# A change to a kernel

A Trainium2 kernel in Tile for eight cores. Each change is traced through the code before it is run; then its result is given, and at the end why.

## The inputs

From the reference program:

~~~python
kernel_name = 'mk_conv_seq_d1_conv_nchw256_r2_31b3e3'
_drawn_inputs = setup_float32
def setup_float32(seed: int=0):
    np.random.seed(seed)
    _w = jnp.asarray
    def _rec_inputs():
        import jax
        import jax.numpy as jnp
        _gk = jax.random.key(0)
        x = 7.22e-05 + 1 * jax.random.normal(jax.random.fold_in(_gk, 1), (8, 128, 32, 32), jnp.float32)
        return x
    x = _rec_inputs()
    def _L0_conv_setup():
        import jax, jax.numpy as jnp
        import numpy as np
        BN_EPS = 1e-05
        key = jax.random.key(0)
        ks = jax.random.split(key, 8)
        B, C, H, W = (8, 128, 32, 32)
        Ci = 64
        s_in = 1.0 / np.sqrt(C)
        s_int = 1.0 / np.sqrt(Ci)
        return {'x': jax.random.normal(ks[0], (B, C, H, W), jnp.float32), 'w_g': jax.random.normal(ks[1], (Ci, C), jnp.float32) * s_in, 'b_g': jnp.zeros((Ci,), jnp.float32), 'w_theta': jax.random.normal(ks[2], (Ci, C), jnp.float32) * s_in, 'b_theta': jnp.zeros((Ci,), jnp.float32), 'w_phi': jax.random.normal(ks[3], (Ci, C), jnp.float32) * s_in, 'b_phi': jnp.zeros((Ci,), jnp.float32), 'w_out': jax.random.normal(ks[4], (C, Ci), jnp.float32) * s_int, 'b_out': jnp.zeros((C,), jnp.float32), 'bn_gamma': jnp.ones((C,), jnp.float32), 'bn_beta': jnp.zeros((C,), jnp.float32), 'bn_mean': jnp.zeros((C,), jnp.float32), 'bn_var': jnp.ones((C,), jnp.float32)}
    _L0_conv_all = _L0_conv_setup()
    _L0_conv_in = {k: v for k, v in _L0_conv_all.items() if k in ('w_g', 'b_g', 'w_theta', 'b_theta', 'w_phi', 'b_phi', 'w_out', 'b_out', 'bn_gamma', 'bn_beta', 'bn_mean', 'bn_var')}
    del _L0_conv_all
    return {'x': x, 'L0_conv_w_g': _L0_conv_in['w_g'], 'L0_conv_b_g': _L0_conv_in['b_g'], 'L0_conv_w_theta': _L0_conv_in['w_theta'], 'L0_conv_b_theta': _L0_conv_in['b_theta'], 'L0_conv_w_phi': _L0_conv_in['w_phi'], 'L0_conv_b_phi': _L0_conv_in['b_phi'], 'L0_conv_w_out': _L0_conv_in['w_out'], 'L0_conv_b_out': _L0_conv_in['b_out'], 'L0_conv_bn_gamma': _L0_conv_in['bn_gamma'], 'L0_conv_bn_beta': _L0_conv_in['bn_beta'], 'L0_conv_bn_mean': _L0_conv_in['bn_mean'], 'L0_conv_bn_var': _L0_conv_in['bn_var']}
def setup_float32(seed=0):
    import zlib
    import numpy as np
    out = dict(_drawn_inputs(seed))
    spreads = {'L0_conv_b_g': (0.0, 0.1),
     'L0_conv_b_theta': (0.0, 0.1),
     'L0_conv_b_phi': (0.0, 0.1),
     'L0_conv_b_out': (0.0, 0.1),
     'L0_conv_bn_gamma': (1.0, 0.2),
     'L0_conv_bn_beta': (0.0, 0.1),
     'L0_conv_bn_mean': (0.0, 0.1),
     'L0_conv_bn_var': (1.0, 0.2)}
    factors = {}
    for name, (base, spread) in spreads.items():
        noise = np.random.default_rng([zlib.crc32(name.encode()), seed]).standard_normal(out[name].shape)
        drawn = base * np.exp(spread * noise) if base else spread * noise
        out[name] = jnp.asarray(drawn.astype(out[name].dtype))
    for name, factor in factors.items():
        out[name] = (out[name] * factor).astype(out[name].dtype)
    return out
def setup_inputs():
    return {k: jnp.asarray(v).astype(jnp.bfloat16) for k, v in setup_float32(0).items()}
~~~

## The kernel

This version passes the check below.

~~~python
import concourse.bass as bass
import concourse.tile as tile
from concourse import masks, mybir
from concourse.libnrt import get_dma_mask_from_physical, logical_to_physical_core_id
from concourse.libnrt import CoreAddress
F32 = mybir.dt.float32
BF16 = mybir.dt.bfloat16
ACT = mybir.ActivationFunctionType
ALU = mybir.AluOpType
ET = mybir.EngineType
N = 1024
NB = 8
PIECES = [(0, 256), (256, 256), (512, 256), (768, 256)]
SENDS = [(0, 256), (256, 256), (512, 128), (640, 128), (768, 128), (896, 128)]
SHIFT = 60.0
R_LO, R_HI = 2.0 ** -60, 2.0 ** 80
C_LO, C_HI = 2.0 ** -15, 2.0 ** 15
def input_shard_spec():
    return {"x": (("core_a", "core_b", "hbm"), None, None, None)}
def _rank0_route(arm):
    base = arm.logical - arm.logical % 8
    me = arm.pa.phys
    phys = logical_to_physical_core_id(base % 128, arm.node_id_4)
    dst = CoreAddress.from_physical(phys)
    return dict(pid=dst.pnc, routing_id=dst.rid, dma_engine_mask=get_dma_mask_from_physical(me, phys))
def kernel(tc, ins, outs):
    nc = tc.nc
    out = outs[0]
    p = "L0_conv_"
    col = lambda name: ins[p + name][:].rearrange("(p o) -> p o", o=1)
    with (
        tc.sbuf_pool(name="const", bufs=1) as cp,
        tc.sbuf_pool(name="work", bufs=2) as wp,
        tc.psum_pool(name="ps", bufs=1) as pp,
    ):
        warm = cp.tile([128, 512], BF16, name="warm")
        nc.vector.memset(warm[:], 0.0)
        wth = cp.tile([128, 128], BF16, name="wth")
        wph = cp.tile([128, 128], BF16, name="wph")
        wg = cp.tile([128, 128], BF16, name="wg")
        wout = cp.tile([128, 64], BF16, name="wout")
        x = cp.tile([128, N], BF16, name="x")
        bth = cp.tile([128, 1], BF16, name="bth")
        bg = cp.tile([128, 1], BF16, name="bg")
        vecs = {k: cp.tile([128, 1], BF16, name="v_" + k) for k in ("b_out", "bn_gamma", "bn_beta", "bn_mean", "bn_var")}
        xin = ins["x"][0].rearrange("c h w -> c (h w)")
        nc.sync.dma_start(out=wth[0:64, :], in_=ins[p + "w_theta"][:, :])
        nc.sync.dma_start(out=wph[0:64, :], in_=ins[p + "w_phi"][:, :])
        for lo, hi in ((0, 128), (128, 512), (512, N)):
            nc.sync.dma_start(out=x[:, lo:hi], in_=xin[:, lo:hi])
        nc.sync.dma_start(out=wout[:], in_=ins[p + "w_out"][:, :])
        nc.vector.memset(bth[64:128, :], 0.0)
        nc.vector.memset(wg[64:128, :], 0.0)
        nc.gpsimd.dma_start(out=bth[0:64, :], in_=col("b_theta"))
        nc.gpsimd.dma_start(out=wg[0:64, :], in_=ins[p + "w_g"][:, :])
        nc.vector.memset(bg[64:128, :], 0.0)
        nc.gpsimd.dma_start(out=bg[0:64, :], in_=col("b_g"))
        for k in ("bn_var", "bn_gamma", "bn_mean", "b_out", "bn_beta"):
            nc.sync.dma_start(out=vecs[k][:], in_=col(k))
        for w in (wth, wph):
            nc.vector.memset(w[64:128, :], 0.0)
        wos = [cp.tile([128, 128], BF16, name=f"wos{h}") for h in range(2)]
        single = [cp.tile([128, 128], BF16, name=f"single{h}") for h in range(4)]
        wsc = cp.tile([128, 128], BF16, name="wsc")
        nc.vector.memset(wsc[:, 64:128], 0.0)
        for half_used in wos[1:] + single:
            nc.vector.memset(half_used[:], 0.0)
        ident = cp.tile([128, 128], BF16, name="ident")
        masks.make_identity(nc, ident[:])
        half = cp.tile([128, 1], F32, name="half")
        nc.gpsimd.memset(half[:], -0.5)
        gq = cp.tile([128, NB, 65], BF16, name="gq")
        ones = cp.tile([128, 1], BF16, name="ones")
        nc.gpsimd.memset(ones[:], 1.0)
        every = [[cp.tile([128, 4, w], BF16, name=f"every{i}_{h}") for h in range(2)] for i, (lo, w) in enumerate(PIECES)]
        mine = [cp.tile([128, w], BF16, name=f"mine{i}") for i, (lo, w) in enumerate(PIECES)]
        inv = cp.tile([128, 1], F32, name="inv")
        order = cp.tile([128, 1], BF16, name="order")
        e0 = cp.tile([128, 1], F32, name="e0")
        e = cp.tile([128, 1], F32, name="e")
        xe = cp.tile([128, N], F32, name="xe")
        a = cp.tile([128, 128], BF16, name="a")
        t = cp.tile([128, N], BF16, name="t")
        wgu = cp.tile([128, 65], BF16, name="wgu")
        rall = cp.tile([128, NB], F32, name="rall")
        okw = cp.tile([128, 2 * NB], F32, name="okw")
        okc = cp.tile([128, NB], F32, name="okc")
        okp = cp.tile([128, 1], BF16, name="okp")
        cnt = cp.tile([1, 1], F32, name="cnt")
        cnts = cp.tile([1, NB, 1], F32, name="cnts")
        total = cp.tile([1, 1], mybir.dt.int32, name="total")
        ps = {}
        zns = [cp.tile([128, 128], BF16, name=f"zn{h}") for h in range(2)]
        prs = [cp.tile([128, NB, 128], BF16, name=f"p{i}") for i in range(NB)]
        ys = [cp.tile([128, 128], BF16, name=f"y{i}") for i in range(NB)]
        def heat(name, *widths):
            d = pp.tile([128, max(widths)], F32, name=f"heat_{name}", tag="A")
            for w in widths:
                nc.tensor.matmul(d[:, 0:w], warm[:, 0:128], warm[:, 0:w], start=True, stop=True)
        def t_mm(lo, hi, tag):
            t_ps = pp.tile([128, hi - lo], F32, name=f"t_ps{lo}", tag=tag)
            nc.tensor.matmul(t_ps[:], a[:], x[:, lo:hi], start=True, stop=True)
            return t_ps
        def gather_g(tag):
            ps["g"] = pp.tile([128, NB, 128], F32, name="g_ps", tag=tag)
            for m in range(NB):
                nc.tensor.matmul(ps["g"][:, m, 0:65], x[:, m * 128:(m + 1) * 128], wgu[:], start=True, stop=True)
        def shift_mm(tag):
            ps["e"] = pp.tile([128, 1], F32, name="e_ps", tag=tag)
            nc.tensor.matmul(ps["e"][:], wos[0][:], bg[:], start=True, stop=True)
        def score_mm(i, lo, hi, tag=None):
            if tag:
                ps["s%d" % i] = pp.tile([128, NB, 128], F32, name=f"s{i}", tag=tag)
            for m in range(lo, hi):
                nc.tensor.matmul(ps["s%d" % i][:, m, :], x[:, m * 128:(m + 1) * 128], t[:, i * 128:(i + 1) * 128], start=True, stop=True)
        def expo(i, lo=0, hi=NB):
            nc.scalar.activation(prs[i][:, lo:hi, :], ps["s%d" % i][:, lo:hi, :], ACT.Exp, bias=-SHIFT)
        def value_mm(i, tag, a, n, lo=0, hi=NB):
            if tag:
                ps["z%d" % a] = pp.tile([128, n, 65], F32, name=f"z{a}", tag=tag)
            for m in range(lo, hi):
                nc.tensor.matmul(ps["z%d" % a][:, i - a, :], prs[i][:, m, :], gq[:, m, 0:65], start=(m == 0), stop=(m == NB - 1))
        def recip(i, n):
            nc.vector.reciprocal(rall[:, i:i + n], ps["z%d" % i][:, :, 64])
        def normalise(i, zn, n, off=0):
            z = ps["z%d" % i]
            if n == 2:
                nc.vector.tensor_tensor(zn[:].rearrange("p (a b) -> p a b", a=2), z[:, :, 0:64], rall[:, i:i + 2].rearrange("p (a b) -> p a b", b=1).to_broadcast([128, 2, 64]), ALU.mult)
            else:
                nc.vector.tensor_tensor(zn[:, off:off + 64], z[:, 0, 0:64], rall[:, i:i + 1].to_broadcast([128, 64]), ALU.mult)
        def flip(i, zn, tag):
            ps[i] = pp.tile([128, 128], F32, name=f"y_ps{i}", tag=tag)
            nc.tensor.matmul(ps[i][:], zn[:], ident[:], start=True, stop=True)
        def project(i, y, n, tag):
            ps["o%d" % i] = pp.tile([128, 128 * n], F32, name=f"o{i}", tag=tag)
            for h in range(n):
                nc.tensor.matmul(ps["o%d" % i][:, 128 * h:128 * h + 128], wos[h][:], y[:], start=True, stop=True)
        def emit(a, i, src, w):
            lo = i * 128
            k, off = divmod(lo, 256)
            nc.vector.tensor_tensor(mine[k][:, off:off + w], ps["o%d" % a][:, src:src + w], xe[:, lo:lo + w], ALU.add)
        def add_x(eng, k):
            lo = k * 256
            if eng is nc.gpsimd:
                eng.tensor_tensor(xe[:, lo:lo + 256], x[:, lo:lo + 256], e[:].to_broadcast([128, 256]), ALU.add)
            else:
                eng.tensor_scalar(xe[:, lo:lo + 256], x[:, lo:lo + 256], e[:], None, ALU.add)
        with tc.manual_schedule(engines={ET.PE, ET.Activation, ET.DVE, ET.Pool}):
            nc.gpsimd.tensor_scalar(inv[:], vecs["bn_var"][:], 1e-5, None, ALU.add)
            nc.gpsimd.tensor_tensor(inv[:], inv[:], half[:], ALU.pow)
            nc.gpsimd.tensor_tensor(inv[:], inv[:], vecs["bn_gamma"][:], ALU.mult)
            nc.gpsimd.tensor_scalar(wsc[:, 0:64], wout[:], inv[:], None, ALU.mult)
            nc.gpsimd.tensor_tensor(e0[:], vecs["b_out"][:], vecs["bn_mean"][:], ALU.subtract)
            nc.gpsimd.tensor_tensor(e0[:], e0[:], inv[:], ALU.mult)
            nc.gpsimd.tensor_tensor(e0[:], e0[:], vecs["bn_beta"][:], ALU.add)
            heat("load", *([512] * 5), 128)
            for h, (tag, copy) in enumerate((("ot", nc.vector.tensor_copy), ("z", nc.scalar.copy))):
                a_ps = pp.tile([128, 64], F32, name=f"a_ps{h}", tag=tag)
                nc.tensor.matmul(a_ps[:], wth[:], wph[:, 64 * h:64 * h + 64], start=True, stop=True)
                copy(a[:, 64 * h:64 * h + 64], a_ps[:])
            heat("fold", 512)
            for h, (tag, copy) in enumerate((("C", nc.vector.tensor_copy), ("z", nc.scalar.copy))):
                t0 = t_mm(64 * h, 64 * h + 64, tag)
                copy(t[:, 64 * h:64 * h + 64], t0[:])
            t1 = t_mm(128, 256, "ot")
            nc.scalar.copy(t[:, 128:256], t1[:])
            t2 = t_mm(256, 512, "B")
            nc.vector.tensor_copy(t[:, 256:512], t2[:])
            s0 = [pp.tile([128, 4, 128], F32, name=f"s0_{h}", tag=tag) for h, tag in enumerate(("z", "ot"))]
            for h in range(2):
                for m in range(4 * h, 4 * h + 4):
                    nc.tensor.matmul(s0[h][:, m - 4 * h, :], x[:, m * 128:(m + 1) * 128], t[:, 0:128], start=True, stop=True)
                nc.scalar.activation(prs[0][:, 4 * h:4 * h + 4, :], s0[h][:], ACT.Exp, bias=-SHIFT)
                if h == 0:
                    u_ps = pp.tile([128, 1], F32, name="u_ps", tag="A")
                    nc.tensor.matmul(u_ps[:], wph[:], bth[:], start=True, stop=True)
                    nc.vector.tensor_copy(wgu[:, 64:65], u_ps[:])
                    wgT_ps = pp.tile([128, 64], F32, name="wgT_ps", tag="C")
                    nc.tensor.matmul(wgT_ps[:], wg[:], ident[:, 0:64], start=True, stop=True)
                    nc.vector.tensor_copy(wgu[:, 0:64], wgT_ps[:])
            score_mm(1, 0, 2, "A")
            gather_g("B")
            score_mm(1, 2, NB)
            nc.scalar.activation(gq[:, :, 64], ps["g"][:, :, 64], ACT.Exp)
            ps["t3"] = t_mm(512, 1024, "z")
            nc.vector.tensor_tensor(gq[:, :, 0:64], ps["g"][:, :, 0:64], gq[:, :, 64:65].to_broadcast([128, NB, 64]), ALU.mult)
            expo(1)
            score_mm(2, 0, 4, "C")
            flip("wos", wsc, "ot")
            score_mm(2, 4, NB)
            nc.vector.tensor_copy(wos[0][:], ps["wos"][:])
            nc.vector.tensor_copy(t[:, 512:768], ps["t3"][:, 0:256])
            score_mm(3, 0, 4, "B")
            nc.gpsimd.tensor_copy(wos[1][64:128, :], wos[0][0:64, :])
            score_mm(3, 4, NB)
            expo(2)
            shift_mm("A")
            nc.vector.tensor_copy(t[:, 768:1024], ps["t3"][:, 256:512])
            value_mm(0, "ot", 0, 2)
            value_mm(1, None, 0, 2)
            nc.vector.tensor_tensor(e[:], ps["e"][:], e0[:], ALU.add)
            score_mm(4, 0, 4, "A")
            recip(0, 2)
            score_mm(5, 0, 4, "C")
            add_x(nc.vector, 2)
            score_mm(4, 4, NB)
            normalise(0, zns[0], 2)
            value_mm(2, "z", 2, 2)
            add_x(nc.vector, 1)
            add_x(nc.gpsimd, 0)
            flip(0, zns[0], "ot")
            nc.vector.tensor_copy(ys[0][:], ps[0][:])
            expo(3)
            value_mm(3, None, 2, 2)
            expo(4)
            recip(2, 2)
            normalise(2, zns[1], 2)
            score_mm(5, 4, NB)
            add_x(nc.gpsimd, 3)
            project(0, ys[0], 2, "ot")
            score_mm(7, 0, 4, "B")
            emit(0, 0, 0, 256)
            expo(5)
            score_mm(6, 0, 4, "A")
            flip(2, zns[1], "z")
            score_mm(6, 4, NB)
            value_mm(4, "ot", 4, 1)
            nc.vector.tensor_copy(ys[2][:], ps[2][:])
            project(2, ys[2], 2, "z")
            recip(4, 1)
            emit(2, 2, 0, 256)
            normalise(4, single[0], 1)
            value_mm(5, "C", 5, 1)
            recip(5, 1)
            normalise(5, single[1], 1)
            score_mm(7, 4, NB)
            expo(6)
            flip(4, single[0], "ot")
            nc.vector.tensor_copy(ys[4][:], ps[4][:])
            value_mm(6, "z", 6, 1)
            expo(7, 0, 4)
            flip(5, single[1], "A")
            recip(6, 1)
            project(4, ys[4], 1, "C")
            nc.vector.tensor_copy(ys[5][:], ps[5][:])
            expo(7, 4, NB)
            value_mm(7, "ot", 7, 1, 0, 4)
            normalise(6, single[2], 1)
            project(5, ys[5], 1, "A")
            emit(4, 4, 0, 128)
            value_mm(7, None, 7, 1, 4, NB)
            flip(6, single[2], "B")
            emit(5, 5, 0, 128)
            recip(7, 1)
            nc.scalar.copy(ys[6][:], ps[6][:])
            normalise(7, single[3], 1)
            project(6, ys[6], 1, "A")
            flip(7, single[3], "C")
            emit(6, 6, 0, 128)
            nc.scalar.copy(ys[7][:], ps[7][:])
            project(7, ys[7], 1, "ot")
            emit(7, 7, 0, 128)
            nc.gpsimd.tensor_scalar(okw[:, NB:2 * NB], gq[:, :, 64], C_LO, None, ALU.is_ge)
            nc.gpsimd.tensor_scalar(okc[:], gq[:, :, 64], C_HI, None, ALU.is_le)
            nc.gpsimd.tensor_tensor(okw[:, NB:2 * NB], okw[:, NB:2 * NB], okc[:], ALU.mult)
            nc.vector.tensor_scalar(okw[:, 0:NB], rall[:], R_LO, None, ALU.is_ge)
            nc.vector.scalar_tensor_tensor(okw[:, 0:NB], rall[:], R_HI, okw[:, 0:NB], ALU.is_le, ALU.mult)
            with nc.allow_low_precision(reason="holds only 0 and 1"):
                nc.vector.tensor_reduce(okp[:], okw[:], mybir.AxisListType.X, ALU.min)
            cnt_ps = pp.tile([1, 1], F32, name="cnt_ps", tag="z")
            nc.tensor.matmul(cnt_ps[:], okp[:], ones[:], start=True, stop=True)
            nc.vector.tensor_copy(cnt[:], cnt_ps[:])
        groups = [list(range(8))]
        flat = out.rearrange("b c h w -> c b (h w)")
        with tc.collective(replica_groups=groups, shared_outs=[ev[:] for pair in every for ev in pair] + [cnts[:]], sems=2 * len(PIECES) + 1) as cc:
            for arm in tc.SwitchCoreId([ET.Pool, ET.SP], n=128):
                rank = arm.logical % 8
                route = _rank0_route(arm)
                with tc.manual_schedule(engines={ET.Pool}):
                    for lo, w in SENDS if rank else ():
                        k, h = divmod(lo, 256)
                        for _ in range((0, 1, 0, 0)[k] + (rank >= 4) * (k < 3)):
                            nc.gpsimd.tensor_copy(order[:], mine[k][:, h:h + 1])
                        cc.remote_dma(every[k][rank // 4][:, rank % 4, h:h + w], mine[k][:, h:h + w], remote_sem=cc.sems[2 * k + rank // 4], **route)
                if rank == 0:
                    cc.wait_entry_barrier(synchronizes=[])
                    with tc.manual_schedule(engines={ET.SP}):
                        own = lambda k: nc.sync.dma_start(out=flat[:, 0, 256 * k:256 * k + 256], in_=mine[k][:])
                        own(0)
                        for k, (lo, w) in enumerate(PIECES):
                            for h, first in enumerate((1, 0)):
                                inc = 0
                                for r in range(4 * h + first, 4 * h + 4):
                                    src = logical_to_physical_core_id((arm.logical - rank + r) % 128, arm.node_id_4)
                                    inc += get_dma_mask_from_physical(src, arm.pa.phys).bit_count()
                                cc.wait_inc(cc.sems[2 * k + h], inc * sum(lo <= at < lo + w for at, _ in SENDS), acquire=[every[k][h][:]])
                                nc.sync.dma_start(out=flat[:, 4 * h + first:4 * h + 4, lo:lo + w], in_=every[k][h][:, first:4, :])
                                if h == (k == 2) and k < 3:
                                    own(k + 1)
            got = cc.remote_dma_broadcast_einops(cnts[:], cnt[:], remote_sem=cc.sems[-1], repeat="R p f -> S p R f")
            cc.wait_inc(cc.sems[-1], got, acquire=[cnts[:]])
        with nc.allow_low_precision(reason="holds only whole numbers up to 1024"):
            nc.vector.tensor_reduce(total[:], cnts[:].rearrange("p r f -> p (r f)"), mybir.AxisListType.X, ALU.add)
        good = nc.values_load(total[:], skip_runtime_bounds_check_because="only compared with a constant")
        with tc.If(good < 128 * NB, preferred_fallthrough_block=False):
            mx = cp.tile([128, NB], F32, name="mx")
            minef = cp.tile([128, N], BF16, name="minef")
            everyf = cp.tile([128, NB, N], BF16, name="everyf")
            uf = cp.tile([128, 1], F32, name="uf")
            nc.vector.tensor_copy(uf[:], wgu[:, 64:65])
            g2 = cp.tile([128, 128], BF16, name="g2")
            g2_ps = pp.tile([128, 128], F32, name="g2_ps", tag="z")
            nc.tensor.matmul(g2_ps[:], wg[:], wos[0][:], start=True, stop=True)
            nc.vector.tensor_copy(g2[:], g2_ps[:])
            gp = cp.tile([128, NB, 129], BF16, name="gp")
            nc.gpsimd.memset(gp[:, :, 128:129], 1.0)
            for h in range(2):
                t_ps = t_mm(512 * h, 512 * h + 512, "z")
                nc.vector.tensor_scalar(t[:, 512 * h:512 * h + 512], t_ps[:], uf[:], None, ALU.add)
                g_ps = pp.tile([128, 4, 128], F32, name=f"fg{h}", tag="ot")
                for k in range(4):
                    m = 4 * h + k
                    nc.tensor.matmul(g_ps[:, k, :], x[:, m * 128:(m + 1) * 128], g2[:], start=True, stop=True)
                nc.vector.tensor_copy(gp[:, 4 * h:4 * h + 4, 0:128], g_ps[:])
            for i in range(NB):
                lo = i * 128
                s = pp.tile([128, N], F32, name=f"fs{i}", tag="AB"[i % 2])
                for h in range(0, N, 512):
                    nc.tensor.matmul(s[:, h:h + 512], t[:, lo:lo + 128], x[:, h:h + 512], start=True, stop=True)
                nc.vector.tensor_reduce(mx[:, i:i + 1], s[:], mybir.AxisListType.X, ALU.max, negate=True)
                pf = wp.tile([128, N], BF16, name=f"fp{i}", tag="fp")
                nc.scalar.activation(pf[:], s[:], ACT.Exp, bias=mx[:, i:i + 1])
                pt_ps = pp.tile([128, NB, 128], BF16, name=f"fpt_ps{i}", tag="C")
                for m in range(NB):
                    nc.tensor.transpose(pt_ps[:, m, :], pf[:, m * 128:(m + 1) * 128], ident[:])
                pt = wp.tile([128, NB, 128], BF16, name=f"fpt{i}", tag="fpt")
                nc.vector.tensor_copy(pt[:], pt_ps[:])
                z = pp.tile([128, 129], F32, name=f"fz{i}", tag="z")
                for m in range(NB):
                    nc.tensor.matmul(z[:], pt[:, m, :], gp[:, m, :], start=(m == 0), stop=(m == NB - 1))
                nc.vector.reciprocal(rall[:, i:i + 1], z[:, 128:129])
                zn = wp.tile([128, 128], BF16, name=f"fzn{i}", tag="fzn")
                nc.vector.tensor_scalar(zn[:], z[:, 0:128], rall[:, i:i + 1], None, ALU.mult)
                o = pp.tile([128, 128], F32, name=f"fo{i}", tag="ot")
                nc.tensor.matmul(o[:], zn[:], ident[:], start=True, stop=True)
                nc.vector.tensor_tensor(minef[:, lo:lo + 128], o[:], xe[:, lo:lo + 128], ALU.add)
            with tc.collective(replica_groups=groups, shared_outs=[everyf[:]], sems=1) as cf:
                inc = cf.remote_dma_broadcast_einops(everyf[:], minef[:], remote_sem=cf.sems[0], repeat="R p f -> S p R f")
                cf.wait_inc(cf.sems[0], inc, acquire=[everyf[:]])
            nc.sync.dma_start(out=flat[:, :, :], in_=everyf[:])
~~~

## The check

Each version is built for the chip and then run in the instruction-level simulator with its race detector on. The run must end, and the outputs must be finite and agree with the reference within bounds. A version can fail by a data race, a semaphore race, a deadlock, NaN or inf, wrong values, a read of memory that it has not written, or a refusal by the build. The simulator fills memory that was never written with NaN and refuses most reads of bytes that still belong to an earlier tile. Tile gives a tile its slot at its first write; tiles of one tag take their slots in the order in which the code first writes them, while other ready work may be reordered; a deadlock over slots is found when the kernel is built.

## Change 1, to the kernel above

~~~diff
--- before.py
+++ after.py
@@ -75,6 +75,7 @@
         every = [[cp.tile([128, 4, w], BF16, name=f"every{i}_{h}") for h in range(2)] for i, (lo, w) in enumerate(PIECES)]
         mine = [cp.tile([128, w], BF16, name=f"mine{i}") for i, (lo, w) in enumerate(PIECES)]
         inv = cp.tile([128, 1], F32, name="inv")
+        seen = cp.tile([1, 1], F32, name="seen")
         order = cp.tile([128, 1], BF16, name="order")
         e0 = cp.tile([128, 1], F32, name="e0")
         e = cp.tile([128, 1], F32, name="e")
@@ -210,6 +211,7 @@
             add_x(nc.gpsimd, 0)
             flip(0, zns[0], "ot")
             nc.vector.tensor_copy(ys[0][:], ps[0][:])
+            nc.vector.tensor_copy(seen[:], xe[0:1, 768:769])
             expo(3)
             value_mm(3, None, 2, 2)
             expo(4)
~~~

### Trace

1. Hunk 1 adds `seen = cp.tile([1, 1], F32, name="seen")` to the bufs=1 SBUF pool `const`, under its own tag, between `inv` and `order`. Hunk 2 adds `nc.vector.tensor_copy(seen[:], xe[0:1, 768:769])` on the Vector queue, between the copy of `ps[0]` into `ys[0]` and `expo(3)`. It reads partition 0, column 768 of `xe` and writes `seen`. No PSUM bank, no semaphore of the collectives and no PSUM pool tag is touched.

2. Hunk 1: is the tile legal, and is there room? It holds one fp32 value on one partition. The Trainium skill's SBUF page gives about 208 KiB usable per partition; the growth is one small padded slot, so no sum is needed. The name `seen` does not occur elsewhere, so no tag is shared and no slot is waited for. Closed by the unique name and bufs=1.

3. Hunk 2, legality: source and destination are both SBUF, fp32, shape [1, 1], starting at partition 0. Column 768 is byte 3072 of the `xe` row, a multiple of 4. Column 768 is below N = 1024, so the access lies inside the tile. The operands are legal for the Vector engine.

4. Hunk 2, who writes column 768 before this read? `xe` is created by `xe = cp.tile([128, N], F32, name="xe")`; no memset and no DMA fills it. Its only writer is `add_x`, with `lo = k * 256` and a width of 256. The calls in code order are:
   - `add_x(nc.vector, 2)` writes 512 to 767.
   - `add_x(nc.vector, 1)` writes 256 to 511.
   - `add_x(nc.gpsimd, 0)` writes 0 to 255.
   - the new copy reads column 768.
   - `add_x(nc.gpsimd, 3)` writes 768 to 1023, after `expo(4)`, `recip(2, 2)` and `normalise(2, zns[1], 2)`.

   The boundary is exact: piece 2 ends at 767, and 768 is the first column of piece 3. At the point of the copy three of the four pieces have writers, and the element read is in the fourth.

5. Could the Pool write run first anyway? The block is `tc.manual_schedule(engines={ET.PE, ET.Activation, ET.DVE, ET.Pool})`, so these queues keep the order of the code. The dependency between the copy and `add_x(nc.gpsimd, 3)` is derived from the traced accesses: the read comes first in the code, the write second, so the generated edge makes Pool wait for the Vector read (write after read). Nothing makes the Vector read wait for the later Pool write. The copy therefore sees the bytes before their first write on every schedule.

6. Is that a race instead? The two accesses are ordered by the edge in step 5, read before write, so no unordered pair remains. The earlier `xe` writers cover other columns.

7. Could the added edge close a cycle? Pool's `add_x(nc.gpsimd, 3)` waits for the Vector copy. That copy follows `nc.vector.tensor_copy(ys[0][:], ps[0][:])`, which needs `flip(0, zns[0], "ot")`, which needs `normalise(0, ...)`. None of these needs piece 3 of `xe`; its first user is `emit(6, 6, 0, 128)`, with lo = 768, much later. No cycle.

8. Neighbours on the Vector queue: the preceding copy writes `ys[0]` and the next Vector instruction is `recip(2, 2)`, which writes `rall`. Neither shares bytes with `seen`. The copy has a single SBUF input, so the Trainium skill's hang condition for two SBUF inputs starting in different quadrants does not name it as the first instruction.

9. Do the bytes hold something else that is finite? `xe` is in a pool with bufs=1 under a tag of its own and no pool in the code is released before it, so no earlier write into that column is printed. The simulator fills such memory with NaN. `seen` has no reader, so the value reaches neither `mine`, `cnt` nor an output; wrong output values do not follow. The fault is the read itself.

10. Weighing: one fault is found, certain on every schedule: the Vector copy reads `xe[0:1, 768:769]` before `add_x(nc.gpsimd, 3)`, the only writer of that column. A NaN in `seen` would be a consequence of the same read. No build rule, race or deadlock stands before it. The forecast is a failure by a read of memory that was never written.

Verdict before the run: it reads memory that it has not written, or goes out of bounds (chance of passing: 4 in 100).

### Result

The version read memory that it had not written, or went out of bounds.

~~~text
concourse.bass_interp.WorkerFailure: Worker process crashed during simulation: 1 (exit code 1), 2 (exit code 1), 3 (exit code 1), 4 (exit code 1), 5 (exit code 1), 6 (exit code 1), 7 (exit code 1), 8 (exit code 1)
Worker 1 raised RuntimeError: Attempt to read data for sbuf tensor xe_176 (id: 47) accessed memory that's uninitialized
(The other workers' errors are in this exception's `raised`, and on stderr.)
~~~

## Trying a fix

Step 4 of the trace found this fault. The message's `xe_176` is the tile `xe`, and the uninitialized read is `xe[0:1, 768:769]` in the added copy. The repair must put that copy after `add_x(nc.gpsimd, 3)`, the line that writes column 768.

~~~diff
--- before.py
+++ after.py
@@ -212,5 +212,4 @@
             flip(0, zns[0], "ot")
             nc.vector.tensor_copy(ys[0][:], ps[0][:])
-            nc.vector.tensor_copy(seen[:], xe[0:1, 768:769])
             expo(3)
             value_mm(3, None, 2, 2)
@@ -220,4 +219,5 @@
             score_mm(5, 4, NB)
             add_x(nc.gpsimd, 3)
+            nc.vector.tensor_copy(seen[:], xe[0:1, 768:769])
             project(0, ys[0], 2, "ot")
             score_mm(7, 0, 4, "B")
~~~

The copy now follows the only writer of column 768, so the traced read after write makes Vector wait for Pool. That Pool instruction needs only `x` and `e`, and `e` is written by an earlier Vector instruction, so no cycle forms. `seen` has no other user, and the copy takes no PSUM slot and changes no count of the collectives. A second fault behind the first is unlikely, since everything else is the passing kernel. Chance of passing: 96 in 100.

The patched version passed the check.

The run confirms that the copy passes once it stands behind `add_x(nc.gpsimd, 3)`; the patched version was not run on a chip. The patch cures the fault: `seen` now receives a written value. It gives up the copy's place ahead of `expo(3)`, and Vector now waits there for Pool before `emit(0, 0, 0, 256)`. Directly behind that `emit` would be another place for the copy.

## Why change 1 failed

The rule comes from the check's text: memory that was never written may as a rule not be read. Tile derives a dependency from the order of the code, so a write placed later waits for the read and cannot supply it. Before the change the first read of column 768 was in `emit(6, 6, 0, 128)`, behind its writer, and that order protected it.

On a chip (not run) the copy would put stale bytes into `seen`. Nothing in the code reads `seen`, so the output would not change: only the checker objects.

The trace in hindsight. The forecast was right. Steps 4 and 5 decided it and hold: the writer of the column stands behind the copy, and the dependency makes the Pool write wait for the read, never the reverse. Step 7's "its first user is `emit(6, 6, 0, 128)`" holds: 6 * 128 = 768, while `emit(4, 4, 0, 128)` starts at 512 and `emit(5, 5, 0, 128)` at 640, and `emit(2, 2, 0, 256)` ends at 511. The result bears out step 9's reading that the read itself fails, before any NaN in `seen` could matter. The patched version passed with the order of the read and its writer reversed, which agrees with both deciding steps.

To carry over. When an added read takes a slice of a tile that is filled piece by piece, work out which piece holds the column and check that this piece's writer stands earlier in the code; a write placed later is ordered after the read, not before it.
